# A change to a kernel

A Trainium2 kernel in raw Bass. Each change is traced through the code before it is run; then its result is given, and at the end why.

## The inputs

From the reference program:

~~~python
kernel_name = 'mk_audio_tower_d1_tok_audfeat1024_r4_31e672'
~~~

The reference program's inputs, by name, type and shape:

~~~text
x: float32 [32, 375, 80]
L0_tok_W1: float32 [640, 256]
L0_tok_b1: float32 [256]
L0_tok_W2: float32 [256, 256]
L0_tok_b2: float32 [256]
L0_tok_gamma: float32 [256]
L0_tok_beta: float32 [256]
L0_attn_kernel: float32 [3, 16, 256, 64]
L0_attn_WO: float32 [1, 1024, 256]
L0_ffn_shared_up: float32 [1, 256, 1024]
L0_ffn_shared_down: float32 [1, 1024, 256]
L0_ffn_routed_up: float32 [8, 256, 1024]
L0_ffn_routed_down: float32 [8, 1024, 256]
L0_ffn_router_w: float32 [256, 8]
~~~

## The kernel

This version passes the check below. Parts that the changes do not touch are left out, as marked.

~~~python
from contextlib import ExitStack
import concourse.bass as bass
from concourse import mybir
ALU = mybir.AluOpType
ACT = mybir.ActivationFunctionType
F32 = mybir.dt.float32
F32R = mybir.dt.float32r
I32 = mybir.dt.int32
U32 = mybir.dt.uint32
AX = mybir.AxisListType.X
P = 128
EPS = 1e-5
HI, LO = 0, 1
PASSES = ((HI, HI), (HI, LO), (LO, HI))
# ... lines 15 to 21 left out
def ge(eng, s, value):
    if not (isinstance(value, int) and value <= 0):
# ... lines 24 to 27 left out
def newton(eng, step, y, h, t, consts):
    unit, half3 = (c.broadcast_to([y.shape[0], y.shape[1]]) for c in consts)
    if step == 1:
        return eng.tensor_tensor(y, y, unit, ALU.mult)
    k = (step - 2) % 4
# ... lines 33 to 39 left out
def audio_tower_kernel(nc, x, W1, b1, W2, b2, gamma, beta, qkv_w, WO, sh_up, sh_down, rt_up, rt_down, router_w, out):
# ... lines 41 to 50 left out
    NG = B // GB
    N = GB * TP
# ... lines 53 to 56 left out
    F = sh_up.shape[2]
    FC = F // P
# ... lines 59 to 62 left out
    ln_out = nc.dram_tensor("ln_out", (NG, P, 2, MC * N), F32).ap()
# ... lines 64 to 70 left out
    with ExitStack() as ctx:
        def sb(c, name, shape, dt=F32):
            return c.enter_context(nc.sbuf_tensor(name, shape, dt))
# ... lines 74 to 78 left out
        wA = sb(ctx, "wA", [P, 2, 4096], F32R)
# ... lines 80 to 89 left out
        gcols = lambda g: bass.ds(g * N, N)
        with ExitStack() as c:
# ... lines 92 to 102 left out
            t1 = sb(c, "t1", [P, MC, N])
            t1s = sb(c, "t1s", [P, 2, MC, N], F32R)
# ... lines 105 to 201 left out
            def _(pe):
# ... lines 203 to 210 left out
                def layer1(g, m):
# ... lines 212 to 214 left out
                    for tap, (q, s) in enumerate(TAPS):
                        if g == 0 and m == 0:
                            pe.wait_ge(w_lo, tap + 1)
                        for wp, dp in PASSES:
                            ins = pe.matmul(l1_ps[:, m, 0:N], w1[:, wp, tap, m * P:(m + 1) * P],
# ... lines 220 to 222 left out
                def layer2(g):
# ... lines 224 to 226 left out
                    for m in range(MC):
                        ge(pe, l2_relu, (g - 1) * MC + (m + 1))
                        k = 0
                        for q in range(MC):
                            for wp, dp in PASSES:
                                ins = pe.matmul(l2_ps[:, m, 0:N], w2[:, wp, q, m * P:(m + 1) * P], t1s[:, dp, q, :],
# ... lines 233 to 251 left out
            def _(act):
                def turned_hi(g, b):
# ... lines 254 to 256 left out
                    act.activation(grp[g % 2][:, HI, :, b, 0:FG], tr_ps[:, b % 2, 0:3, 0:FG], ACT.Copy).then_inc(grp_hi, 1)
                def relu1(g, m):
                    ge(act, l1_split, (g - 1) * MC + (m + 1))
                    act.wait_ge(l1_done, g * MC + (m + 1))
                    act.activation(t1[:, m, :], l1_ps[:, m, 0:N], ACT.Relu, bias=b1c[:, m:m + 1]).then_inc(l1_relu, 1)
                def relu2(g, m):
                    act.wait_ge(l2_done, g * MC + (m + 1))
                    act.activation(hT[:, m, gcols(g)], l2_ps[:, m, 0:N], ACT.Relu, bias=b2c[:, m:m + 1]
                                   ).then_inc(l2_relu, 1)
                def attn_part(k):
                    act.wait_ge(attn_in[k % 4], 16 * (1 if k < 4 else 1 + ATTN_LOADS[k]))
                    w = (wA, wB)[k // 4]
                    act.activation(w[:, HI, quarter(k)], raw_w[:, quarter(k)], ACT.Copy).then_inc(attn_hi, 1)
# ... lines 270 to 275 left out
                for i, part in enumerate(W_PARTS):
                    act.wait_ge(w_in[i], 32 if i == 1 else 16)
                    for q in part:
                        to = w1[:, HI, q, :] if q < 5 else w2[:, HI, q - 5, :]
# ... lines 280 to 297 left out
            def _(dve):
                def turned_lo(g, b):
                    dve.wait_ge(grp_hi, g * GB + (b + 1))
                    dve.tensor_tensor(grp[g % 2][:, LO, :, b, 0:FG], tr_ps[:, b % 2, 0:3, 0:FG],
                                      grp[g % 2][:, HI, :, b, 0:FG], ALU.subtract).then_inc(grp_lo, 1)
                def split1(g, m):
                    ge(dve, l2_done, g * MC)
                    dve.wait_ge(l1_relu, g * MC + (m + 1))
                    dve.tensor_copy(t1s[:, HI, m, :], t1[:, m, :]).then_inc(l1_hi, 1)
                    dve.wait_ge(l1_hi, g * MC + (m + 1))
                    dve.tensor_tensor(t1s[:, LO, m, :], t1[:, m, :], t1s[:, HI, m, :], ALU.subtract
# ... lines 309 to 313 left out
                def attn_part(k):
                    dve.wait_ge(attn_hi, k + 1)
                    w = (wA, wB)[k // 4]
                    dve.tensor_tensor(w[:, LO, quarter(k)], raw_w[:, quarter(k)], w[:, HI, quarter(k)], ALU.subtract
# ... lines 318 to 321 left out
                for q in range(7):
                    dve.wait_ge(w_hi, q + 1)
                    to, hi_part = ((w1[:, i, q, :] if q < 5 else w2[:, i, q - 5, :]) for i in (LO, HI))
                    dve.tensor_tensor(to, raw_s[:, q, :], hi_part, ALU.subtract).then_inc(w_lo, 1)
# ... lines 326 to 351 left out
                for step in range(1, ROOT_STEPS):
                    chain.then(newton(dve, step, bn_scale[:, :], bn_t[:, 0, :], bn_t[:, 1, :], root_consts(P)))
# ... lines 354 to 356 left out
                chain.then(dve.tensor_tensor(bn_shift[:, :], bet[:, :], bn_shift[:, :], ALU.subtract))
        hs = [sb(ctx, "hs%d" % i, [P, MC, N]) for i in (1, 2)]
# ... lines 359 to 365 left out
        sx = sb(ctx, "sx", [P, 2, MC, N], F32R)
        split2 = sb(ctx, "split2", [P, 2, MC, N], F32R)
# ... lines 368 to 375 left out
        both = sb(ctx, "both", small)
# ... lines 377 to 414 left out
        with ExitStack() as c:
            NU = 2 * NJ
            VW = 2 * P
            xg = sb(c, "xg", [P, 2, MC, N], F32R)
            qT = sb(c, "qT", [P, 2, N])
            kT = sb(c, "kT", [P, 2, N])
# ... lines 421 to 463 left out
            def number(g, tile, back=0):
# ... lines 465 to 468 left out
                if not isinstance(g, int):
                    return (g - 1) * size["middle"] + (before + series["middle"].index(tile) + 1 - back * size["middle"])
                g -= back
                if g < 0:
                    return series["start"].index(tile) + 1
                if g == 0:
                    return size["start"] + series["first"].index(tile) + 1
                if g < NG - 1:
                    return before + (g - 1) * size["middle"] + series["middle"].index(tile) + 1
                before += (NG - 2) * size["middle"]
                if g == NG - 1:
                    return before + series["last"].index(tile) + 1
                return before + size["last"] + series["drain"].index(tile) + 1
# ... lines 482 to 498 left out
            def logits_tile(pe, g, n):
                pe.wait_ge(ln[1]["lo"], n * MC + MC)
                begin(pe, g, "logits")
                for b in range(GB):
                    for m in range(MC):
                        to = pj_ps[0:TP, 1, b * 2 * E:(b + 1) * 2 * E]
                        pe.matmul(to, split2[:, HI, m, b * TP:(b + 1) * TP], rw_s[:, m, :, :].rearrange("p s e -> p (s e)"),
                                  start=(m == 0), stop=False)
                        ins = pe.matmul(to[:, 0:E], split2[:, LO, m, b * TP:(b + 1) * TP], rw_s[:, m, HI, :],
                                        start=False, stop=(m == 1))
                ins.then_inc(filled[1], 1)
            def rank_tile(pe, g, n):
# ... lines 511 to 513 left out
                pe.matmul(to[:, 0:GB * E], before_w[:, :], both[0:SL, :, :].rearrange("p b e -> p (b e)"),
                          start=True, stop=False)
                for k in range(1, GB):
                    pe.matmul(to[:, k * E:GB * E], ones_w[:, :],
                              both[0:SL, 0:GB - k, :].rearrange("p b e -> p (b e)"), start=False, stop=(k == GB - 1))
                for b in range(GB):
                    ins = pe.matmul(to[:, GB * E:(GB + 1) * E], ones_w[:, :], both[0:SL, b, :],
                                    start=(b == 0), stop=(b == GB - 1))
                ins.then_inc(filled[1], 1)
            def take_rows(act, g, i, r, n, x):
                act.wait_ge(filled[0], number(g, "p%d%d" % (i + 1, r)))
                if r == 0 and not (isinstance(n, int) and n == 0):
# ... lines 526 to 528 left out
            def hi(act, g, i, m, n):
                act.wait_ge(filled[m], number(g, "z%d%d" % (i + 1, m)))
                if i == 0:
                    for b in range(2):
                        if m == 0 and not (isinstance(g, int) and g < 0):
                            act.wait_ge(filled[b], number(g, "v3%d" % (2 + b)))
                elif m == 0 and not (isinstance(n, int) and n == 0):
# ... lines 536 to 538 left out
                act.activation(to[:, HI, m, :], pj_ps[:, m, 0:N], ACT.Copy).then_inc(ln[i]["hi"], 1)
# ... lines 540 to 562 left out
            def root(eng, i, n):
                for step in range(1, ROOT_STEPS):
                    eng.wait_ge(ln[i]["chain"], n * LN_STEPS + 3 + step)
                    newton(eng, step, row_r[i][:, :], row_h[i][:, :], row_t[i][:, :], root_consts(TP)).then_inc(ln[i]["chain"], 1)
            def normalise(dve, g, i, n, x, to):
                dve.wait_ge(ln[i]["chain"], n * LN_STEPS + LN_STEPS)
                if to is x_rows and not (isinstance(n, int) and n == 0):
# ... lines 570 to 572 left out
                for b in range(GB):
                    ins = dve.tensor_scalar(to[:, b, :], x[:, b, :], row_mv[i][:, b, 0:1], row_r[i][:, b:b + 1],
                                            ALU.subtract, ALU.mult)
                ins.then_inc(ln[i]["out"], 1)
            def lo(dve, i, m, n):
                dve.wait_ge(ln[i]["hi"], n * MC + (m + 1))
                to, z = (xg, split2)[i], pj_ps[:, m, 0:N]
                dve.tensor_tensor(to[:, LO, m, :], z, to[:, HI, m, :], ALU.subtract
                                  ).then_inc(*((taken[m], 1) if i == 0 else (ln[1]["lo"], 1)))
            def keep(dve, m, n):
                dve.tensor_tensor(hT[:, m, gcols(n)], hs[1][:, m, :], pj_ps[:, m, 0:N], ALU.add).then_inc(taken[m], 1)
            R_STEPS = 11
            R_AFTER = {"max": 1, "shift": 2, "recip": 3, "scale": 4, "top": 5, "index": 6, "expert": 7, "masks": 8,
                       "both": 9, "pick": 10, "slots": 11}
            wide = lambda a: a.unsqueeze(2).broadcast_to(small)
            def route(dve, n, step, at=None):
                done = lambda ins: ins.then_inc(r_chain, 1)
                if step in R_AFTER:
                    dve.wait_ge(r_chain, n * R_STEPS + R_AFTER[step])
                if step == "copy":
                    done(dve.tensor_reduce(ex[:, :, :], at, AX, ALU.add))
                elif step == "max":
                    done(dve.tensor_reduce(row_mx[:, :], ex[:, :, :], AX, ALU.max))
                elif step == "shift":
                    dve.tensor_tensor(ex[:, :, :], ex[:, :, :], wide(row_mx[:, :]), ALU.subtract
                                      ).then_inc(logits_shifted, 1)
                elif step == "sum":
                    dve.wait_ge(logits_exp, n + 1)
                    done(dve.tensor_reduce(row_sum[:, :], ex[:, :, :], AX, ALU.add))
                elif step == "recip":
                    done(dve.reciprocal(row_sum[:, :], row_sum[:, :]))
                elif step == "scale":
                    done(dve.tensor_tensor(ex[:, :, :], ex[:, :, :], wide(row_sum[:, :]), ALU.mult))
                elif step == "top":
# ... lines 607 to 610 left out
                elif step == "index":
# ... lines 612 to 615 left out
                elif step == "expert":
                    done(dve.tensor_copy(idx[:, :, :], top_i[:, :, 0:2]))
                elif step == "masks":
# ... lines 619 to 622 left out
                elif step == "both":
                    dve.tensor_tensor(both[:, :, :], mask[:, 0, :, :], mask[:, 1, :, :], ALU.add).then_inc(masks_done, 1)
                elif step == "rank":
                    ranks = at[:, 0:GB * E].rearrange("p (b e) -> p b e", e=E)
                    done(dve.tensor_tensor(rank[:, :, :], ranks, next_row[:, :].unsqueeze(1).broadcast_to(small), ALU.add))
                elif step == "pick":
# ... lines 629 to 631 left out
                elif step == "slots":
# ... lines 633 to 637 left out
            def take_ranks(dve, g, n):
                dve.wait_ge(filled[1], number(g, "rank"))
                route(dve, n, "rank", pj_ps[0:TP, 1, 0:(GB + 1) * E])
# ... lines 641 to 643 left out
            def take_logits(dve, g, n):
                dve.wait_ge(filled[1], number(g, "logits"))
                route(dve, n, "copy", pj_ps[0:TP, 1, 0:GB * 2 * E].rearrange("p (b s e) -> p b e s", b=GB, s=2))
# ... lines 647 to 674 left out
            def _(sp):
# ... lines 676 to 679 left out
                sp.dma_start(raw2[:, 2048:4096].rearrange("p (c n) -> p c n", c=FC),
# ... lines 681 to 690 left out
            def _(pe):
# ... lines 692 to 702 left out
                def qk_tile(g, tile):
# ... lines 704 to 706 left out
                    for m in range(MC):
                        for wp, dp in PASSES:
                            at = m * 2048 + t * 1024 + j * P
                            ins = pe.matmul(pj_ps[:, t, 0:N], wA[:, wp, at:at + P], xg[:, dp, m, :],
# ... lines 711 to 743 left out
                def output(g, j, ms=range(MC)):
# ... lines 745 to 747 left out
                    for m in ms:
                        for k, (wp, dp) in enumerate(PASSES):
                            at = 2048 + j * HD + m * P
                            ins = pe.matmul(y_ps[:, m, 0:N], wB[:, wp, at:at + P],
# ... lines 752 to 824 left out
            def _(act):
                def take(g, tile):
                    act.wait_ge(filled[0], number(g, tile))
                def take_q(g, j, n):
                    take(g, "q%d" % j)
                    ge(act, scores_done, n * NJ + (j - 1))
                    act.activation(qT[:, j % 2, :], pj_ps[:, 0, 0:N], ACT.Copy).then_inc(taken[0], 1)
# ... lines 832 to 836 left out
                def normalise_batch(n):
                    if not (isinstance(n, int) and n == 0):
                        act.wait_ge(filled[0], number(n - 1, "p11", back=1))
                    for m in range(MC):
                        ins = act.activation(hs[0][:, m, :], hT[:, m, gcols(n)], ACT.Identity,
                                             bias=bn_shift[:, m:m + 1], scale=bn_scale[:, m:m + 1])
                    ins.then_inc(affine, 1)
                def affine_in_place(n):
                    act.wait_ge(affine, n + 1)
                    for m in range(MC):
                        ins = act.activation(hT[:, m, gcols(n)], hT[:, m, gcols(n)], ACT.Identity,
                                             bias=bn_shift[:, m:m + 1], scale=bn_scale[:, m:m + 1])
                    ins.then_inc(in_place, 1)
                def exps(g, u):
                    act.wait_ge(shifted, g * NU + (u + 1))
                    act.activation(prob[:, u % 4, :, 0:SL], prob[:, u % 4, :, 0:SL], ACT.Exp, scale=SCALE
# ... lines 853 to 857 left out
                def take_o(g, j):
                    act.wait_ge(pv_done, g * NJ + (j + 1))
                    ge(act, wo_done, g * NJ + (j - 1))
                    act.activation(oT[:, j % 2, HI, :, :].rearrange("p b t -> p (b t)"), o_ps[:, 0:N], ACT.Copy
# ... lines 862 to 904 left out
                def shared_hi(q):
# ... lines 906 to 908 left out
                    act.activation(wA[:, HI, cols], raw2[:, cols], ACT.Copy).then_inc(sh_hi, 1)
# ... lines 910 to 925 left out
            def _(dve):
                def take(g, tile):
                    dve.wait_ge(filled[1], number(g, tile))
                def take_k(g, j, n):
                    take(g, "k%d" % j)
                    ge(dve, scores_done, n * NJ + (j - 1))
                    dve.tensor_copy(kT[:, j % 2, :], pj_ps[:, 1, 0:N]).then_inc(taken[1], 1)
# ... lines 933 to 937 left out
                def add(n):
                    dve.wait_ge(wo_done, n * NJ + NJ)
                    dve.wait_ge(in_place, n + 1)
                    if not (isinstance(n, int) and n == 0):
                        dve.wait_ge(taken[1], number(n, "z21"))
                    for m in range(MC):
                        ins = dve.tensor_tensor(hs[1][:, m, :], hT[:, m, gcols(n)], y_ps[:, m, 0:N], ALU.add)
                    ins.then_inc(h_added, 1)
                def shift(g, u):
# ... lines 947 to 951 left out
                    dve.tensor_tensor(prob[:, u % 4, :, 0:SL], s4, mx[:, u % 2, :].unsqueeze(2).broadcast_to([TP, 4, SL]),
                                      ALU.subtract).then_inc(shifted, 1)
# ... lines 954 to 959 left out
                def take_o(g, j):
                    dve.wait_ge(o_hi, g * NJ + (j + 1))
                    dve.tensor_tensor(oT[:, j % 2, LO, :, :].rearrange("p b t -> p (b t)"), o_ps[:, 0:N],
                                      oT[:, j % 2, HI, :, :].rearrange("p b t -> p (b t)"), ALU.subtract
                                      ).then_inc(o_lo, 1)
                def routing(s, place, n):
                    plan = {12: ("max", "shift", ""), 13: ("sum", "recip", "scale top"), 14: ("", "", "index expert"),
                            15: ("", "masks both", "pick slots")}
                    for step in plan.get(s, ("", "", ""))[place].split():
                        route(dve, n, step)
# ... lines 970 to 1023 left out
                def shared_lo(q):
                    dve.wait_ge(sh_hi, q + 1)
                    cols = slice(q * 1024, (q + 1) * 1024)
                    dve.tensor_tensor(wA[:, LO, cols], raw2[:, cols], wA[:, HI, cols], ALU.subtract)
# ... lines 1028 to 1042 left out
                    g = NG - 1
                    total(g, NU - 1)
                    take_o(g, NJ - 2)
                    shared_lo(2)
                    shared_lo(3)
                    take_o(g, NJ - 1)
                    add(g)
                run(dve, start, group, drain)
            @block.gpsimd
            def _(pool):
                def group(g, behind, ahead, scattering=True):
                    for u in range(NU):
                        pool.wait_ge(recip_done, g * NU + (u + 1))
                        p = prob[:, u % 4, :, 0:SL]
                        pool.tensor_tensor(p, p, rc[:, u % 2, :].unsqueeze(2).broadcast_to([TP, 4, SL]), ALU.mult
                                           ).then_inc(scaled, 1)
                        if u == 4 and ahead:
                            root(pool, 0, g + 1)
                        if u == 6 and behind:
                            root(pool, 1, g - 1)
                        if scattering and u < GB:
                            scatter(pool, g - 2, 2 * u, x_rows)
                            scatter(pool, g - 2, 2 * u + 1, x_rows)
                def start():
                    pool.memset(prob[:, :, :, :], 0.0).then_inc(ring_zero, 1)
                    pool.memset(zeros[:, :], 0.0).then_inc(ring_zero, 1)
                    pool.memset(before_w[:, :], 1.0).then_inc(ones_set, 1)
                    pool.memset(ones_w[:, :], 1.0).then_inc(tri_set, 1)
                    pool.wait_ge(ones_set, 1)
                    pool.affine_select(out=before_w[:, :], in_=before_w[:, :], compare_op=ALU.is_gt, fill=0.0, base=0,
                                       pattern=[[1, TP]], channel_multiplier=-1).then_inc(tri_set, 1)
                    pool.wait_ge(rw_in, 16)
                    pool.tensor_tensor(rw_s[:, :, HI, :], rw[:, :, :], zero_c[:, 0:1].unsqueeze(2).broadcast_to([P, MC, E]),
                                       ALU.add).then_inc(rw_hi, 1)
                    pool.wait_ge(rw_hi, 1)
                    pool.tensor_tensor(rw_s[:, :, LO, :], rw[:, :, :], rw_s[:, :, HI, :], ALU.subtract).then_inc(rw_lo, 1)
                start()
                group(0, False, True, False)
                group(1, True, True, False)
                with pool.Fori(2, NG - 1) as g:
                    group(g, True, True)
                group(NG - 1, True, False)
        raw_sh.close()
        with ExitStack() as c:
            G1 = 3
            YR = 8
            raw = sb(c, "raw", [P, 4096])
            limits = sb(c, "limits", [1, MAXT - 1])
            over = sb(c, "over", [1, E, MAXT - 1])
# ... lines 1092 to 1098 stand in the diff
            rows_out = sb(c, "rows_out", [P, 2, HD])
            fin = sb(c, "fin", [P, 2 * QG, HD])
            meta_t = sb(c, "meta_t", [P, SL])
            meta_in = sb(c, "meta_in", [4 * NQ, QR])
            p_q = sb(c, "p_q", [P, 2, NQ])
            slot_q = sb(c, "slot_q", [P, 2, NQ], U32)
            up_ps = ps(c, "up_ps", [P, 4, 512])
            dn_ps = ps(c, "dn_ps", [P, MC, 512])
            tr_ps = pj_ps
            act_ps = (dn_ps[:, 1, 0:ET], tr_ps[:, 1, 0:ET])
            tiles_set = sem(c, "tiles_set")
            v_chain = sem(c, "t_chain")
            up_done = sem(c, "up_done")
            gelu_done = sem(c, "gelu_done")
            act_hi = sem(c, "act_hi")
            act_lo = sem(c, "act_lo")
            dn_done = sem(c, "dn_done")
            summed = sem(c, "summed")
            bt_done = sem(c, "bt_done")
            bt_out = sem(c, "bt_out")
            base_stored = sem(c, "base_stored")
            w0_in = sem(c, "w0_in")
            w0_hi = sem(c, "w0_hi")
            w0_lo = sem(c, "w0_lo")
            w_in = sem(c, "w_in")
            w_hi = sem(c, "w_hi")
            w_split = sem(c, "w_split")
            rows_loaded = sem(c, "rows_loaded")
            xt_done = sem(c, "rxt_done")
            x_hi = sem(c, "rx_hi")
            x_lo = sem(c, "rx_lo")
            rup_done = sem(c, "rup_done")
            rgelu_done = sem(c, "rgelu_done")
            ract_lo = sem(c, "ract_lo")
            rdn_done = sem(c, "rdn_done")
            y_out = sem(c, "y_out")
            y_stored = sem(c, "y_stored")
            rows_ready = sem(c, "rows_ready")
            packed = sem(c, "packed")
            meta_turned = sem(c, "meta_turned")
            meta_out = sem(c, "meta_out")
            meta_stored = sem(c, "meta_stored")
            meta_loaded = sem(c, "meta_loaded")
            meta_back = sem(c, "meta_back")
            meta_set = sem(c, "meta_set")
            weighed = sem(c, "weighed")
            summed_y = sem(c, "summed_y")
            closed = sem(c, "closed")
            gathered = [sem(c, "gathered_%d" % b) for b in range(YR)]
# ... lines 1148 to 1152 left out
            weights = (wB, wA)
            LN, LG = NG - 1, NG
# ... lines 1155 to 1160 left out
            def first_row(e, t):
                return nc.s_assert_within(e * CAP + t * ET, 0, E * CAP - ET,
                                          skip_runtime_bounds_check_because="an expert's tiles are among its slots")
# ... lines 1164 to 1167 left out
            def _(pool):
                for s in (rgelu_done, y_out, ract_lo, y_stored, rdn_done, xt_done):
                    pool.sem_inc(s, 1)
                for i in range(2 * GB):
                    scatter(pool, LN - 1, i, x_rows)
                for i in range(2 * GB):
                    scatter(pool, LN, i, rows[1])
                def fetch(n, par, up, down):
                    w = weights[par]
                    pool.dma_start(raw[:, 0:2048].rearrange("p (c n) -> p c n", c=MC), up).then_inc(w_in, 16)
                    pool.dma_start(raw[:, 2048:4096].rearrange("p (c n) -> p c n", c=FC), down).then_inc(w_in, 16)
                    pool.wait_ge(w_in, n * 32)
                    if isinstance(n, int) and n == 1:
                        pool.wait_ge(dn_done, G1)
                    else:
                        pool.wait_ge(rdn_done, 1 + tiles_before(pool, n - 1))
                    for q in range(4):
                        cols = slice(q * 1024, (q + 1) * 1024)
                        pool.tensor_tensor(w[:, HI, cols], raw[:, cols], zero_c[:, 0:1].broadcast_to([P, 1024]), ALU.add
                                           ).then_inc(w_hi, 1)
                        pool.wait_ge(w_hi, (n - 1) * 4 + (q + 1))
                        ins = pool.tensor_tensor(w[:, LO, cols], raw[:, cols], w[:, HI, cols], ALU.subtract)
# ... lines 1190 to 1216 left out
            def _(sp):
# ... lines 1218 to 1238 left out
                def store_last(r):
                    sp.wait_ge(closed, 2 + r)
                    to = out[LN * GB + 2 * r:LN * GB + 2 * r + 2].rearrange("b s n -> s b n")
# ... lines 1242 to 1245 left out
                sp.dma_start(raw[:, 2048:4096].rearrange("p (c n) -> p c n", c=FC),
                             rt_down[0].rearrange("(c p) n -> p c n", p=P)).then_inc(w0_in, 16)
                sp.wait_ge(up_done, FC)
                load_split(sp, 1)
                store_split(sp, LN)
                for g in range(2, G1 + 1):
                    sp.wait_ge(up_done, g * FC)
# ... lines 1253 to 1261 left out
                sp.wait_ge(tiles_set, 1)
                sp.wait_ge(scattered, 2 * B * 16)
                with sp.Fori(0, E) as e:
                    n, t0 = tiles_of(sp, e)
                    with sp.Fori(0, n) as t:
                        sp.wait_ge(xt_done, 1 + t0 + t)
                        sp.dma_start(rows_in[:, :, :], slots[bass.ds(first_row(e, t), ET), :].rearrange("(p a) n -> p a n", a=2)
                                     ).then_inc(rows_loaded, 16)
                n, t0 = tiles_of(sp, E - 1)
                sp.wait_ge(xt_done, 1 + t0 + n)
                sp.wait_ge(y_stored, 1 + 16)
                sp.dma_start(rows_in[:, :, :], slots[0:ET, :].rearrange("(p a) n -> p a n", a=2)).then_inc(rows_loaded, 16)
                store(G1 - 1)
                load_base(0)
                load_base(1)
                store_out(0)
                load_base(2)
                store(G1)
                store_out(1)
                load_base(3)
                store(G1 + 1)
                store_out(2)
                load_base(4)
                store_out(3)
                store(G1 + 2)
                load_base(5)
                store_out(4)
                store(G1 + 3)
                load_base(6)
                store_out(5)
                store_out(6)
                store_last(0)
                store_last(1)
                sp.wait_ge(out_done[0], NG // 2 * 32)
                sp.wait_ge(out_done[1], (NG // 2 + 1) * 32)
            @block.tensor
            def _(pe):
                def turn(g):
                    pe.wait_ge(summed, g + 1)
                    ge(pe, bt_out, g * 2)
                    for r in range(2):
                        for q in range(2):
                            for m in range(MC):
                                b = 2 * r + q
                                ins = pe.transpose(tr_ps[0:TP, r, q * HD + m * P:q * HD + (m + 1) * P],
                                                   bg[:, m, b * TP:(b + 1) * TP], ident[:, :])
                        ins.then_inc(bt_done, 1)
                def up(w, g, fs=range(FC)):
                    if fs[0] == 0:
# ... lines 1311 to 1317 stand in the diff
                                at = m * F + f * P
                                ins = pe.matmul(up_ps[:, f % 4, 0:N], w[:, wp, at:at + P], sx[:, dp, m, :],
                                                start=(k == 0), stop=(k == 5))
                                k += 1
                        ins.then_inc(up_done, 1)
                def down(w, g, fs=range(FC)):
                    if fs[0] == 0 and not (isinstance(g, int) and g == 0):
                        pe.wait_ge(summed, g)
                    for f in fs:
                        pe.wait_ge(act_lo, g * FC + (f + 1))
                        for m in range(MC):
                            for k, (wp, dp) in enumerate(PASSES):
                                at = 2048 + f * HD + m * P
                                ins = pe.matmul(dn_ps[:, m, 0:N], w[:, wp, at:at + P], act_s[:, dp, f, :],
                                                start=(f == 0 and k == 0), stop=(f == FC - 1 and k == 2))
                    if fs[-1] == FC - 1:
                        ins.then_inc(dn_done, 1)
                def turn_rows(n0):
                    pe.wait_ge(rows_loaded, n0 * 16 + 16)
                    for m in range(MC):
                        for a in range(2):
                            ins = pe.transpose(tr_ps[:, 0, (2 * m + a) * P:(2 * m + a + 1) * P],
                                               rows_in[:, a, m * P:(m + 1) * P], ident[:, :])
                    ins.then_inc(xt_done, 1)
                def tile(w, e, n0):
                    pe.wait_ge(w_split, e + 1)
                    pe.wait_ge(x_lo, n0 + 1)
                    for f in range(FC):
                        pe.wait_ge(rgelu_done, 1 + n0 * FC + max(f - 3, 0))
                        k = 0
                        for m in range(MC):
                            for wp, dp in PASSES:
                                at = m * F + f * P
                                ins = pe.matmul(up_ps[:, f % 4, 0:ET], w[:, wp, at:at + P], rx[:, dp, m, :],
                                                start=(k == 0), stop=(k == 5))
                                k += 1
                        ins.then_inc(rup_done, 1)
                    pe.wait_ge(bt_out, G1 * 2)
                    turn_rows(n0 + 1)
                    pe.wait_ge(y_out, 1 + n0)
                    for a in range(2):
                        k = 0
                        for f in range(FC):
                            if a == 0:
                                pe.wait_ge(ract_lo, 1 + n0 * FC + (f + 1))
                            for dp, wp in PASSES:
                                at = 2048 + f * HD
                                ins = pe.matmul(dn_ps[:, 0, a * HD:(a + 1) * HD], act_s[:, dp, f, a * P:(a + 1) * P],
                                                w[:, wp, at:at + HD], start=(k == 0), stop=(k == 3 * FC - 1))
                                k += 1
                    ins.then_inc(rdn_done, 1)
                rows_tile(pe, LG, 1, 0, LN)
                up(wA, 0, range(0, 1))
                rows_tile(pe, LG, 1, 1, LN)
                up(wA, 0, range(1, 6))
                back_tile(pe, LG, 1, 0, LN, rows[1])
                back_tile(pe, LG, 1, 1, LN, rows[1])
                up(wA, 0, range(6, 7))
                logits_tile(pe, LG, LN)
                up(wA, 0, range(7, FC))
                down(wA, 0, range(0, 3))
                rank_tile(pe, LG, LN)
                down(wA, 0, range(3, FC))
                up(wA, 1)
                pe.wait_ge(taken[0], number(LG, "z20"))
                pe.wait_ge(taken[1], number(LG, "rank"))
                pe.wait_ge(packed, 1)
                pe.transpose(tr_ps[:, 0, 0:SL], pack[0:SL, :, :, :].rearrange("p a k b -> p (a k b)"), ident[0:SL, 0:SL]
                             ).then_inc(meta_turned, 1)
                down(wA, 1, range(0, 1))
                pe.wait_ge(meta_out, 1)
                turn(0)
                down(wA, 1, range(1, FC))
                up(wA, 2)
                turn(1)
                down(wA, 2, range(0, 3))
                pe.wait_ge(bt_out, 2 * 2)
                pe.wait_ge(meta_loaded, 16)
                pe.transpose(tr_ps[0:QR, 0, 0:4 * NQ], meta_in[:, :], ident[0:4 * NQ, 0:4 * NQ]).then_inc(meta_back, 1)
                down(wA, 2, range(3, 6))
                pe.wait_ge(meta_set, 1)
                turn_rows(0)
                down(wA, 2, range(6, FC))
                pe.wait_ge(x_lo, 1)
                turn(G1 - 1)
                pe.wait_ge(tiles_set, 1)
                with pe.Fori(0, E // 2) as i:
                    for par in range(2):
                        e = i * 2 + par
                        n, t0 = tiles_of(pe, e)
                        with pe.Fori(0, n) as t:
                            tile(weights[par], e, t0 + t)
                pe.wait_ge(w_split, E + 1)
                n, t0 = tiles_of(pe, E - 1)
                pe.wait_ge(x_lo, t0 + n + 1)
                pe.wait_ge(y_out, 1 + t0 + n)
                up(wB, G1)
                down(wB, G1)
                with pe.Fori(G1 + 1, NG) as g:
                    up(wB, g)
                    turn(g - 1)
                    down(wB, g)
                turn(NG - 1)
            @block.scalar
            def _(act):
# ... lines 1423 to 1431 stand in the diff
                        act.wait_ge(bt_done, g * 2 + (r + 1))
                        act.activation(b_rows[:, 2 * r:2 * r + 2, :].rearrange("p b n -> p (b n)"), tr_ps[0:TP, r, :], ACT.Copy
                                       ).then_inc(bt_out, 1)
                def take_x(n0):
                    act.wait_ge(xt_done, 1 + n0 + 1)
                    act.activation(rx[:, HI, :, :].rearrange("p m t -> p (m t)"), tr_ps[:, 0, :], ACT.Copy).then_inc(x_hi, 1)
                def w0_part(q):
                    cols = slice(q * 1024, (q + 1) * 1024)
                    act.activation(wB[:, HI, cols], raw[:, cols], ACT.Copy).then_inc(w0_hi, 1)
                take_rows(act, LG, 1, 0, LN, rows[1])
                take_rows(act, LG, 1, 1, LN, rows[1])
                gelus(0, range(0, 2))
                hi(act, LG, 1, 0, LN)
                hi(act, LG, 1, 1, LN)
                gelus(0, range(2, 4))
                exp_logits(act, LN)
                gelus(0, range(4, FC))
                gelus(1)
                act.wait_ge(meta_turned, 1)
                act.activation(meta_t[:, :], tr_ps[:, 0, 0:SL], ACT.Copy).then_inc(meta_out, 1)
                take_rows_out(0)
                act.wait_ge(w0_in, 32)
                w0_part(0)
                w0_part(1)
                gelus(2, range(0, 4))
                w0_part(2)
                gelus(2, range(4, FC))
                w0_part(3)
                take_rows_out(1)
                take_x(0)
                take_rows_out(2)
                act.wait_ge(bt_out, G1 * 2)
                act.wait_ge(summed, G1)
                act.wait_ge(tiles_set, 1)
                with act.Fori(0, E) as e:
                    n, t0 = tiles_of(act, e)
                    with act.Fori(0, n) as t:
                        n0 = t0 + t
                        for f in range(FC):
                            act.wait_ge(rup_done, n0 * FC + (f + 1))
                            act.wait_ge(ract_lo, 1 + n0 * FC + max(f - 1, 0))
                            act.activation(act_ps[f % 2], up_ps[:, f % 4, 0:ET], ACT.Gelu)
                            if f == 0:
                                act.wait_ge(rdn_done, 1 + n0)
                            act.activation(act_s[:, HI, f, 0:ET], up_ps[:, f % 4, 0:ET], ACT.Gelu).then_inc(rgelu_done, 1)
                        take_x(n0 + 1)
                        act.wait_ge(rdn_done, 1 + n0 + 1)
                        act.wait_ge(y_stored, 1 + n0 * 16)
                        act.activation(rows_out[:, :, :].rearrange("p a n -> p (a n)"), dn_ps[:, 0, :], ACT.Copy
                                       ).then_inc(y_out, 1)
                        act.wait_ge(y_out, 1 + n0 + 1)
                        act.dma_start(slots[bass.ds(first_row(e, t), ET), :].rearrange("(p a) n -> p a n", a=2),
                                      rows_out[:, :, :]).then_inc(y_stored, 16)
                gelus(G1)
                load_split(act, G1 + 1)
                with act.Fori(G1 + 1, NG - 1) as g:
                    gelus(g)
                    load_split(act, g + 1)
                    take_rows_out(g - 1)
                gelus(NG - 1)
                take_rows_out(NG - 2)
            @block.vector
# ... lines 1494 to 1502 stand in the diff
                    ge(dve, bt_done, g * 2)
                    for m in range(MC):
                        ins = dve.tensor_tensor(bg[:, m, :], hT[:, m, gcols(g)], dn_ps[:, m, 0:N], ALU.add)
                    ins.then_inc(summed, 1)
                def combine(b):
                    g, f = divmod(b, QG)
                    if f == 0:
                        dve.wait_ge(base_in[g % 2], g // 2 * 32 + 32)
                    acc = fin[0:QR, g % 2 * QG + f, :]
                    dve.wait_ge(gathered[b % YR], b // YR * 32 + 32)
                    for k, done in ((0, first), (1, combined)):
                        dve.scalar_tensor_tensor(out=acc, in0=y_ring(b, k), scalar=p_q[0:QR, k, b:b + 1], in1=acc,
                                                 op0=ALU.mult, op1=ALU.add).then_inc(done, 1)
                        if k == 0:
                            dve.wait_ge(first, b + 1)
                def weigh(b):
                    p = lambda k: (p_q[0:QR, k, b:b + 1] if b < QL else
                                   pack[0:SL, 1, k, LN * GB + b - QL:LN * GB + b - QL + 1])
                    dve.wait_ge(gathered[b % YR], b // YR * 32 + 32)
                    dve.tensor_scalar(y_ring(b, 0), y_ring(b, 0), p(0), None, ALU.mult).then_inc(weighed, 1)
                    dve.wait_ge(weighed, b - QS + 1)
                    dve.scalar_tensor_tensor(out=y_ring(b, 0), in0=y_ring(b, 1), scalar=p(1), in1=y_ring(b, 0),
                                             op0=ALU.mult, op1=ALU.add).then_inc(summed_y, 1)
                def close_chunks():
                    g = LN - 1
                    dve.wait_ge(base_in[g % 2], g // 2 * 32 + 32)
                    dve.wait_ge(summed_y, QG)
                    for b in range(QS, QL):
                        acc = fin[0:QR, g % 2 * QG + b - QS, :]
                        ins = dve.tensor_tensor(acc, acc, y_ring(b, 0), ALU.add)
                    ins.then_inc(closed, 1)
                def close_clips(r):
                    dve.wait_ge(bt_done, LN * 2 + r + 1)
                    dve.wait_ge(summed_y, QG + 2 * r + 2)
                    dve.wait_ge(base_stored, LN * 32)
                    for q in range(2):
                        ins = dve.tensor_tensor(b_rows[0:SL, 2 * r + q, :], tr_ps[0:SL, r, q * HD:(q + 1) * HD],
                                                y_ring(QL + 2 * r + q, 0), ALU.add)
                    ins.then_inc(closed, 1)
                def take_meta():
                    dve.wait_ge(meta_back, 1)
                    every = tr_ps[0:QR, 0, 0:4 * NQ].rearrange("p (a k q) -> p a k q", a=2, k=2)
                    dve.tensor_copy(slot_q[0:QR, :, :], every[:, 0])
                    dve.tensor_copy(p_q[0:QR, :, :], every[:, 1]).then_inc(meta_set, 1)
                def take_x(n0):
                    dve.wait_ge(x_hi, n0 + 1)
                    dve.tensor_tensor(rx[:, LO, :, :].rearrange("p m t -> p (m t)"), tr_ps[:, 0, :],
                                      rx[:, HI, :, :].rearrange("p m t -> p (m t)"), ALU.subtract).then_inc(x_lo, 1)
                def w0_part(q):
                    cols = slice(q * 1024, (q + 1) * 1024)
                    dve.wait_ge(w0_hi, q + 1)
                    dve.tensor_tensor(wB[:, LO, cols], raw[:, cols], wB[:, HI, cols], ALU.subtract).then_inc(w0_lo, 1)
                def splits(g, fs=range(FC)):
                    for f in fs:
                        split(g, f)
                def count_tiles():
                    ch = Chain(dve, v_chain)
                    for k in range(MAXT - 1):
                        dve.memset(limits[:, k:k + 1], float(ET * (k + 1)))
                    for e in range(E):
                        ins = dve.tensor_scalar(tiles_f[:, 0, e:e + 1], next_row[0:1, e:e + 1], float(-e * CAP), None, ALU.add)
                    ch.then(ins)
                    wide = [1, E, MAXT - 1]
                    ch.then(dve.tensor_tensor(over[:, :, :], tiles_f[:, 0, :].unsqueeze(2).broadcast_to(wide),
                                              limits[:, :].unsqueeze(1).broadcast_to(wide), ALU.is_gt))
                    ch.then(dve.tensor_reduce(tiles_f[:, 0, :], over[:, :, :], AX, ALU.add))
                    ch.then(dve.tensor_scalar(tiles_f[:, 0, :], tiles_f[:, 0, :], 1.0, None, ALU.add))
                    ch.then(dve.memset(tiles_f[:, 1, :], 0.0))
                    for e in range(1, E):
                        ch.then(dve.tensor_tensor(tiles_f[:, 1, e:e + 1], tiles_f[:, 1, e - 1:e], tiles_f[:, 0, e - 1:e],
                                                  ALU.add))
                    dve.tensor_copy(tiles_i[:, :, :], tiles_f[:, :, :]).then_inc(tiles_set, 1)
                moments(dve, LG, 1, LN, rows[1])
                spread(dve, 1, LN)
                root(dve, 1, LN)
                normalise(dve, LG, 1, LN, rows[1], rows[1])
                splits(0, range(0, 1))
                lo(dve, 1, 0, LN)
                lo(dve, 1, 1, LN)
                splits(0, range(1, 2))
                keep(dve, 0, LN)
                keep(dve, 1, LN)
                take_logits(dve, LG, LN)
                route(dve, LN, "max")
                route(dve, LN, "shift")
                splits(0, range(2, 3))
                for step in ("sum", "recip", "scale", "top", "index", "expert", "masks", "both"):
                    route(dve, LN, step)
                splits(0, range(3, 5))
                take_ranks(dve, LG, LN)
                route(dve, LN, "pick")
                route(dve, LN, "slots")
                splits(0, range(5, FC))
                add(0)
                dve.wait_ge(slots_set, NG)
                dve.sem_inc(packed, 1)
                splits(1)
                count_tiles()
                add(1)
                w0_part(0)
                w0_part(1)
                splits(2, range(0, 4))
                w0_part(2)
                splits(2, range(4, FC))
                take_meta()
                take_x(0)
                add(2)
                w0_part(3)
                dve.wait_ge(tiles_set, 1)
                with dve.Fori(0, E) as e:
                    n, t0 = tiles_of(dve, e)
                    with dve.Fori(0, n) as t:
                        n0 = t0 + t
                        for f in range(FC):
                            dve.wait_ge(rgelu_done, 1 + n0 * FC + (f + 1))
                            dve.tensor_tensor(act_s[:, LO, f, 0:ET], act_ps[f % 2], act_s[:, HI, f, 0:ET],
                                              ALU.subtract).then_inc(ract_lo, 1)
                        take_x(n0 + 1)
                n, t0 = tiles_of(dve, E - 1)
                dve.wait_ge(rdn_done, 1 + t0 + n)
                splits(G1)
                add(G1)
                chunks = {G1 + 1: range(0, 6), G1 + 2: range(6, 12), G1 + 3: range(12, 15), G1 + 4: range(15, QS)}
                for g in range(G1 + 1, NG):
                    for f in range(FC):
                        split(g, f)
                        for b in chunks[g][f - 3:f - 2] if f >= 3 else ():
                            combine(b)
                    for b in chunks[g][FC - 3:]:
                        combine(b)
                    if g == LN:
                        for b in range(QS, QL + GB - 1):
                            weigh(b)
                        close_chunks()
                    add(g)
                weigh(QL + GB - 1)
                close_clips(0)
                close_clips(1)
_INS = ["x", "L0_tok_W1", "L0_tok_b1", "L0_tok_W2", "L0_tok_b2", "L0_tok_gamma", "L0_tok_beta", "L0_attn_kernel",
        "L0_attn_WO", "L0_ffn_shared_up", "L0_ffn_shared_down", "L0_ffn_routed_up", "L0_ffn_routed_down",
        "L0_ffn_router_w"]
# ... lines 1644 to 1658 left out
~~~

## The check

Each version is built for the chip and then run in the instruction-level simulator with its race detector on. The run must end, and the outputs must be finite and agree with the reference within bounds. A version can fail by a data race, a semaphore race, a deadlock, NaN or inf, wrong values, a read of memory that it has not written, or a refusal by the build. The simulator fills memory that was never written with NaN and refuses most reads of bytes that still belong to an earlier tile.

## Change 1, to the kernel above

~~~diff
--- before.py
+++ after.py
@@ -1092,7 +1092,6 @@
             tiles_f = sb(c, "tiles_f", [1, 2, E])
             rows_in = sb(c, "rows_in", [P, 2, HD])
             rx = sb(c, "rx", [P, 2, MC, ET], F32R)
-            act_f = sb(c, "act_f", [P, 2, N])
             act_s = sb(c, "act_s", [P, 2, FC, N], F32R)
             bg = sb(c, "bg", [P, MC, N])
             b_rows = sb(c, "b_rows", [TP, GB, HD])
@@ -1311,7 +1310,7 @@
                         pe.wait_ge(sx_in, (g + 1) * 16)
                     for f in fs:
                         if f >= 4 or not (isinstance(g, int) and g == 0):
-                            pe.wait_ge(gelu_done, g * FC + (f - 3))
+                            pe.wait_ge(act_lo, g * FC + (f - 3))
                         k = 0
                         for m in range(MC):
                             for wp, dp in PASSES:
@@ -1423,9 +1422,11 @@
                 def gelus(g, fs=range(FC)):
                     for f in fs:
                         act.wait_ge(up_done, g * FC + (f + 1))
-                        if f >= 2 or not (isinstance(g, int) and g == 0):
-                            act.wait_ge(act_lo, g * FC + (f - 1))
-                        act.activation(act_f[:, f % 2, :], up_ps[:, f % 4, 0:N], ACT.Gelu).then_inc(gelu_done, 1)
+                        if f == 0 and not (isinstance(g, int) and g == 0):
+                            act.wait_ge(dn_done, g)
+                        act.activation(act_s[:, HI, f, :], up_ps[:, f % 4, 0:N], ACT.Gelu).then_inc(act_hi, 1)
+                        act.wait_ge(act_hi, g * FC + (f + 1))
+                        act.activation(up_ps[:, f % 4, 0:N], up_ps[:, f % 4, 0:N], ACT.Gelu).then_inc(gelu_done, 1)
                 def take_rows_out(g):
                     ge(act, base_stored, g * 32)
                     for r in range(2):
@@ -1494,9 +1495,7 @@
             def _(dve):
                 def split(g, f):
                     dve.wait_ge(gelu_done, g * FC + (f + 1))
-                    dve.tensor_copy(act_s[:, HI, f, :], act_f[:, f % 2, :]).then_inc(act_hi, 1)
-                    dve.wait_ge(act_hi, g * FC + (f + 1))
-                    dve.tensor_tensor(act_s[:, LO, f, :], act_f[:, f % 2, :], act_s[:, HI, f, :], ALU.subtract
+                    dve.tensor_tensor(act_s[:, LO, f, :], up_ps[:, f % 4, 0:N], act_s[:, HI, f, :], ALU.subtract
                                       ).then_inc(act_lo, 1)
                 def add(g):
                     dve.wait_ge(dn_done, g + 1)
~~~

### Trace

1. The hunks, in order.
   - Hunk 1 removes the SBUF tile `act_f` `[P, 2, N]`.
   - Hunk 2, PE `up`: the wait before bank `f % 4` of `up_ps` is refilled moves from `gelu_done` to `act_lo`, with the same number `g * FC + (f - 3)`.
   - Hunk 3, ACT `gelus`: the `act_lo` wait goes. A `dn_done >= g` wait comes at f = 0 for g > 0. Gelu now writes `act_s[:, HI, f, :]` (incrementing `act_hi`), then Gelu is written in place in `up_ps[:, f % 4, 0:N]` (incrementing `gelu_done`).
   - Hunk 4, DVE `split`: the `tensor_copy` to HI and its `act_hi` wait go. The subtract reads `up_ps[:, f % 4, 0:N]` in place of `act_f`.

2. Constants. `wA` is `[P, 2, 4096]`. The up half is addressed by `m * F + f * P`, and the down half starts at 2048 with `f * HD`. `hi`/`lo` use m = 0 and 1, so MC = 2, F = 1024 and FC = 8. The calls `up(wA, 0, range(7, FC))` and `gelus(0, range(4, FC))` agree with 8.

3. Hunk 1: does anything printed still read `act_f`? The two readers in `split` and the writer in `gelus` are all replaced. The routed tiles use `act_ps`, a pair of PSUM slices, so the name has no printed use left. SBUF use falls.

4. Hunk 3, operands. ACT reads and writes PSUM in fp32, which the Trainium skill's PSUM page allows (4-byte writes). The HI output is F32R in SBUF, the same kind of output as `act.activation(act_s[:, HI, f, 0:ET], ...)` in the routed tiles. DVE's subtract has one tensor from PSUM and one from SBUF, inside the one-PSUM-input limit. All are legal.

5. Hunk 3, data order. The in-place Gelu overwrites the raw value that the first Gelu reads; `act.wait_ge(act_hi, g * FC + (f + 1))` puts it after that read. `act_hi` counts 1 per f, so g = 0, f = 0 waits for 1 and g = 1, f = 0 waits for 9. DVE's subtract waits for `gelu_done >= g * FC + f + 1`, which follows both Gelus. No gap there.

6. Does HI overwrite what `down(g - 1)` still reads? At g = 1, f = 0 ACT waits for `dn_done >= 1`, raised by the last matmul of `down(wA, 0, ...)`. The LO writes by DVE stay behind `add(g - 1)`, which waits for `dn_done >= g`. Both halves are covered. After the routed tiles, ACT has already waited for `rdn_done` on each tile before it reaches `gelus(G1)`.

7. Hunk 2, bank reuse. With `act_lo` at `g * FC + (f - 3)`, PE refills bank f % 4 only after DVE's subtract of entry f - 4. For f = 4, `act_lo >= 1`; that subtract follows both ACT accesses of the bank. At g = 1, f = 0, `act_lo >= 5` covers entry 4 of group 0. There is no bank conflict from this refill.

8. The new wait is later than the old one, so can it be met in each engine's order? The first trips for g = 0 are listed from the code.
   - PE: `rows_tile(LG, 1, 0)`, `up(wA, 0, range(0, 1))`, `rows_tile(LG, 1, 1)`, `up(wA, 0, range(1, 6))`, then both `back_tile` calls, then `up(wA, 0, range(6, 7))`, `logits_tile`, `up(wA, 0, range(7, FC))`.
   - ACT: two `take_rows`, `gelus(0, range(0, 2))`, `hi(LG, 1, 0)`, `hi(LG, 1, 1)`, `gelus(0, range(2, 4))`, `exp_logits`, and on.
   - DVE: `moments` through `normalise`, `splits(0, range(0, 1))`, `lo(dve, 1, 0, LN)`, `lo(dve, 1, 1, LN)`, `splits(0, range(1, 2))`, and on.

9. PE inside `up(wA, 0, range(1, 6))`. f = 1, 2 and 3 have no bank wait at g = 0. f = 4 waits for `act_lo >= 1`, met by `splits(0, range(0, 1))`: it needs `gelu_done >= 1`, and ACT gives that from `up_done >= 1`. Its DVE predecessors need only the `rows_tile` results and ACT's row copies. So f = 4 proceeds.

10. f = 5 waits for `act_lo >= 2`. The second increment is in `splits(0, range(1, 2))`, behind both `lo` calls on DVE's queue. `lo(dve, 1, 0, LN)` starts with `dve.wait_ge(ln[i]["hi"], n * MC + (m + 1))`, that is LN * 2 + 1. The `hi` calls of earlier n supply LN * 2 at most, so this needs `hi(act, LG, 1, 0, LN)`.

11. That `hi` starts with `act.wait_ge(filled[m], number(g, "z%d%d" % (i + 1, m)))`, which is `filled[0]` at tile "z20" of the drain. Which PE instruction fills it? The body of `back_tile` is left out. But "z20" is the transpose back of the normalised last group, whose `normalise` runs on DVE in this same block, and the PE calls carrying (LG, 1, 0, LN) are `rows_tile`, which fills the "p2" tiles that `take_rows` consumes, and `back_tile(pe, LG, 1, 0, LN, rows[1])`. `logits_tile` and `rank_tile` raise `filled[1]` and come later. So "z20" comes from `back_tile`, queued on PE after f = 5.

12. The ring: PE at f = 5 waits for `act_lo` 2; DVE cannot issue that split until `lo` passes; `lo` waits for ACT's `hi`; `hi` waits for "z20"; "z20" is behind f = 5 on PE. Could another increment break it? The only printed increment of `act_lo` is in `split`. Pool's initial `sem_inc` list is `rgelu_done, y_out, ract_lo, y_stored, rdn_done, xt_done`, without `act_lo`. Nor can PE or DVE skip past its stopped wait.

13. Did the earlier form avoid it? There f = 5 waited for `gelu_done >= 2`, given by `gelus(0, range(0, 2))`, which ACT issues before `hi` and which had no `act_lo` wait for f < 2. The ring is new with hunk 2.

14. Other places, briefly. f = 6 would need `act_lo >= 3`, supplied by `splits(0, range(2, 3))`, which follows `take_logits`. Since `logits_tile` comes after `up(wA, 0, range(6, 7))` on PE, a second ring of the same kind waits there. f = 7 would need `act_lo >= 4`, from `splits(0, range(3, 5))`; its DVE predecessors need logits, which by then precede f = 7.

15. Weighing. Space, operands and data order hold, including the riskiest new access, DVE's read of `up_ps`. The wait at f = 5 of group 0 depends on program order alone, so it cannot be met on any schedule, and no output after it is produced. The forecast is a deadlock at the start of the last block, with PE, DVE and ACT waiting on one another.

Verdict before the run: it deadlocks (chance of passing: 3 in 100).

### Result

The version deadlocked.

~~~text
DeadlockException: Deadlock detected!
simulate(): machine quiescent with 23 timeline(s) still parked — deadlock:
  core 0 I-6699: parked on SemWait { wait: SyncWait { sync_type: semaphore, id: 153, ant_name: Some("slots_set"), wait_mode: sem_ge_imm, wait_value: Some(8), wait_reg: None }, receive_overhead_ns: 8 }
  core 0 I-7088: parked on SemWait { wait: SyncWait { sync_type: semaphore, id: 182, ant_name: Some("up_done"), wait_mode: sem_ge_imm, wait_value: Some(8), wait_reg: None }, receive_overhead_ns: 0 }
  core 0 I-7308: parked on SemWait { wait: SyncWait { sync_type: semaphore, id: 185, ant_name: Some("act_lo"), wait_mode: sem_ge_imm, wait_value: Some(2), wait_reg: None }, receive_overhead_ns: 29 }
  core 0 I-8413: parked on SemWait { wait: SyncWait { sync_type: semaphore, id: 132, ant_name: Some("filled_act"), wait_mode: sem_ge_imm, wait_value: Some(176), wait_reg: None }, receive_overhead_ns: 4 }
  core 0 I-8864: parked on SemWait { wait: SyncWait { sync_type: semaphore, id: 147, ant_name: Some("ln2_hi"), wait_mode: sem_ge_imm, wait_value: Some(15), wait_reg: None }, receive_overhead_ns: 7 }
[cut]
~~~

## Trying a fix

Steps 10 to 12 found this ring: `act_lo` 2 is PE at f = 5, `ln2_hi` 15 is DVE's `lo`, and `filled_act` 176 is likely ACT at "z20". Step 14's ring at f = 6 needs the same cure: earlier splits on DVE.

~~~diff
--- before.py
+++ after.py
@@ -1576,14 +1576,13 @@
                 root(dve, 1, LN)
                 normalise(dve, LG, 1, LN, rows[1], rows[1])
-                splits(0, range(0, 1))
+                splits(0, range(0, 2))
                 lo(dve, 1, 0, LN)
                 lo(dve, 1, 1, LN)
-                splits(0, range(1, 2))
                 keep(dve, 0, LN)
                 keep(dve, 1, LN)
+                splits(0, range(2, 3))
                 take_logits(dve, LG, LN)
                 route(dve, LN, "max")
                 route(dve, LN, "shift")
-                splits(0, range(2, 3))
                 for step in ("sum", "recip", "scale", "top", "index", "expert", "masks", "both"):
                     route(dve, LN, step)
~~~

Split 1 needs only ACT's first two Gelus, so f = 5 passes before `lo`. Split 2 needs Gelu 2, which follows `hi` but not the logits, so f = 6 passes before `logits_tile`. For f = 7, `act_lo` 4 follows logits already issued. Each split still runs once, in order, and later groups find their counts. The risk is a dependency in a left-out line, or a race that the deadlock hid; neither shows in the printed order. Chance of passing: 88 in 100.

The patched version passed the check.

The run confirms the order of DVE's calls: with split 1 before `lo` and split 2 before `take_logits`, the check passes. It does not test the two moves apart, and the patched version was not run on a chip. The patch cures the fault and keeps every hunk of the change. It gives up split 2 in DVE's gap between "shift" and "sum". That `filled_act` is ACT's wait at "z20" was a guess at left-out lines. No other printed place needs mending.

## Why change 1 failed

The rule, from the code and the message: a wait must not depend on an instruction queued behind it on the same engine. Before the change, PE's bank wait at f = 5 counted `gelu_done` 2, which ACT raised ahead of `hi`, so nothing that DVE queued behind `lo` could hold PE back there. A chip would hang too (not run): the debugging page of the Trainium skill names unsatisfiable semaphore waits as a hang cause.

The trace in hindsight. The forecast was right, and step 12 decided it. Step 11 inferred from the calls that `back_tile` fills "z20", since its body is left out; the parked waits fit that. Step 9 also rests partly on left-out row code, and PE reaching its wait at f = 5 settles it. Step 14's second ring was never reached in the failing run; the patched version lacks it because split 2 now comes before `take_logits`.

To carry over. When a buffer-reuse wait moves to a later consumer's semaphore, walk every engine's queue between that consumer and the waiter, and check that nothing needed by the consumer, or by an instruction ahead of it in its queue, is queued behind the wait.
